# A change to a kernel

A Trainium2 kernel in raw Bass. Each change is traced through the code before it is run; then its result is given, and at the end why.

## The inputs

The reference program's inputs, by name, type and shape:

~~~text
x: float32 [2, 1024, 256]
ctx_512: float32 [2, 77, 128]
g_xattn: float32 [2]
g_ffn: float32 [2]
L0_xattn_Wq: float32 [256, 256]
L0_xattn_bq: float32 [256]
L0_xattn_Wk: float32 [128, 256]
L0_xattn_bk: float32 [256]
L0_xattn_Wv: float32 [128, 256]
L0_xattn_bv: float32 [256]
L0_ffn_w1: float32 [256, 1024]
L0_ffn_b1: float32 [1024]
L0_ffn_w2: float32 [1024, 256]
L0_ffn_b2: float32 [256]
L1_xattn_Wq: float32 [256, 256]
L1_xattn_bq: float32 [256]
L1_xattn_Wk: float32 [128, 256]
L1_xattn_bk: float32 [256]
L1_xattn_Wv: float32 [128, 256]
L1_xattn_bv: float32 [256]
L1_xattn_Wo: float32 [256, 256]
L1_xattn_bo: float32 [256]
L1_ffn_wg: float32 [256, 8]
L1_ffn_w1: float32 [8, 256, 1024]
L1_ffn_b1: float32 [8, 1024]
L1_ffn_w2: float32 [8, 1024, 256]
L1_ffn_b2: float32 [8, 256]
~~~

## The kernel

This version passes the check below. Parts that the changes do not touch are left out, as marked.

~~~python
from contextlib import ExitStack
import concourse.bass as bass
from concourse import mybir
F32 = mybir.dt.float32
F32R = mybir.dt.float32r
BF16 = mybir.dt.bfloat16
I32 = mybir.dt.int32
U32 = mybir.dt.uint32
ALU = mybir.AluOpType
ACT = mybir.ActivationFunctionType
AX_X = mybir.AxisListType.X
P = 128
# ... lines 13 to 21 left out
PIECES = [(0, 4), (4, 4), (8, 4), (12, 2), (14, 2)]
APPLY_AT, TURN_AT, COLUMNS_AT = {7: 0, 11: 1, 15: 2}, {8: 0, 12: 1, 16: 2}, {9: 0, 13: 1}
LAG, LAG_B = 3, 4
def bcast(ap, shape):
    return ap.to_broadcast(shape)
def flamingo_gated_two_layers(nc, x, ctx_512, g_xattn, g_ffn,
                              Wq0, bq0, Wk0, bk0, Wv0, bv0, w1_0, b1_0, w2_0, b2_0,
                              Wq1, bq1, Wk1, bk1, Wv1, bv1, Wo1, bo1, wg, w1, b1, w2, b2, out):
    B, S, D = x.shape
    KEYS, CD = ctx_512.shape[1:]
# ... lines 32 to 35 left out
    NC = NT // 4
    KD = D // P
    PAIRS = FF // (2 * P)
    HEADS, HD = 16, D // 16
# ... lines 40 to 45 left out
    NB_PAIRS = NC * PAIRS
    RING = 2 * PAIRS
    BLOCKS = [(0, 0, 2), (0, 2, 2)] + [(e, 0, 4) for e in range(1, NE - 1)] + [(NE - 1, 0, 2), (NE - 1, 2, 2)]
    INPUTS = [(0, 0, 2), (0, 2, 2)] + [(e, 0, 4) for e in range(1, NE)]
# ... lines 50 to 55 left out
    normed_rows = nc.dram_tensor("normed_rows", [TOK, D], F32).ap()
    normed_tiles = normed_rows.rearrange("(t p) d -> p t d", p=P)
    with ExitStack() as ctx:
        def sb(name, shape, dt=F32):
            return ctx.enter_context(nc.sbuf_tensor(name, shape, dt))
        def sem(name):
            return ctx.enter_context(nc.semaphore(name))
        xr = sb("residual", [P, NT, D])
        w_hi = sb("w_hi", [P, RING, 2, 2, 256], F32R)
        w_lo = sb("w_lo", [P, RING, 2, 2, 256], F32R)
        w_raw = sb("w_raw", [P, 2, 2, 2, 256])
        xn = sb("xn", [P, 2, 4, D])
        xT_hi = sb("xT_hi", [P, 2, KD, 512], F32R)
        xT_lo = sb("xT_lo", [P, 2, KD, 512], F32R)
        hT_hi = sb("hT_hi", [P, 4, 2, 512], F32R)
        hT_lo = sb("hT_lo", [P, 4, 2, 512], F32R)
        tmp = sb("tmp", [P, 8192])
        kv = sb("kv", [P, NE * D])
        Vblk = sb("Vblk", [P, KJ, 4, P + HH])
        wq_hi = sb("wq_hi", [P, KD, D], F32R)
        wq_lo = sb("wq_lo", [P, KD, D], F32R)
        wo = sb("wo", [P, KD, D])
        wg_raw = sb("wg_raw", [P, KD, NE])
        wg_hi = sb("wg_hi", [P, KD, NE], F32R)
        wg_lo = sb("wg_lo", [P, KD, NE], F32R)
        b2_bc = sb("b2_bc", [P, D])
        bo_bc = sb("bo_bc", [P, D])
        NBR = 4 + 8 + 8 * NE + 6
        biasT = sb("biasT", [P, NBR])
        ident = sb("ident", [P, P])
        tri = sb("tri", [P, P], BF16)
        tri_up = sb("tri_up", [P, P], BF16)
        ones_bf = sb("ones_bf", [P, P], BF16)
        ones_row = sb("ones_row", [P, P])
        gates = sb("gates", [P, 4])
        tg = sb("tg", [P, 4])
        minus_half = sb("minus_half", [P, 4])
        small = sb("small", [P, 32])
        soft = sb("soft", [P, 2, 3, 4])
        nmaxC = sb("nmaxC", [P, 2, HEADS])
# ... lines 96 to 101 left out
        src_idx = sb("src_idx", [P, SLOT_TILES], I32)
        dst_idx = sb("dst_idx", [P, SLOT_TILES], I32)
        PS = ctx.enter_context(nc.psum_tensor("PS", [P, 8, 512], F32))
# ... lines 105 to 124 left out
        wqT = take(0, KD, D)
        wq0_sb = take(0, KD, D)
        KT0 = take(0, KD, 2 * KEYS)
        wk0_sb = take(0, D)
        wv0_sb = take(0, D)
# ... lines 130 to 133 left out
        wq1_raw = take(0, KD, D)
# ... lines 135 to 138 left out
        wk1_sb = take(0, D)
        eAT = take(1, 512)
        V0 = take(1, 2, D)
        ctxT = take(0, 2, KEYS)
        V1 = take(1, 2, D)
        eA = take(1, 4, KEYS)
        KW = take(1, KD, 2, KEYS)
        wv1_sb = take(1, D)
        bv0_row = take(1, D)
# ... lines 148 to 156 left out
        conc = view(6080, 2, D)
        concT = view(6592, 2, KD, P)
        yC = view(7104, 2, D)
# ... lines 160 to 179 left out
        top = small_take(NT, NE)
# ... lines 181 to 189 left out
        iota_b = small_take(P // 2).bitcast(BF16)
        mask_bf = small_take(NE * NT).bitcast(BF16).rearrange("p (e k t) -> p e k t", e=NE, k=2)
        assert r_at[0] <= 6080
        onehotB = view(6080, 2048).bitcast(BF16).rearrange("p (q n) -> p q n", q=32)
        sel_tok = view(4096, 1024).bitcast(BF16).rearrange("p (q a n) -> p q a n", q=32, a=2)
        sel_gate = view(2048, 1536).bitcast(BF16).rearrange("p (q a n) -> p q a n", q=32, a=3)
        spare = Vblk[:, :, :, :].rearrange("p j a n -> p (j a n)")
        onehotA = spare[:, 0:1024].rearrange("p (q n) -> p q n", q=32)
        maskf, posall = [spare[:, a:a + 256].rearrange("p (e k t) -> p e k t", e=NE, k=2) for a in (1024, 1280)]
        gleft = spare[:, 1536:1568].rearrange("p (k t) -> p k t", k=2)
# ... lines 200 to 205 stand in the diff
        pick_row = w_hi[:, 5, :, :, :].rearrange("p a b c -> p (a b c)").rearrange("p (r n) -> p r n", n=P)
        bias_hl, bias_hi = w_hi[:, 6, 0, 0, 0:P], w_hi[:, 6, 0, 1, 0:P]
        gD = view(0, 2, 2, 512)
        yD = view(2048, 2, 4, D)
        tD = view(4096, 4, D)
        T = PS[:, 0:2, :]
        H = PS[:, 2:6, :].rearrange("p (s f) n -> p s f n", s=2)
        O = PS[:, 6:8, :].rearrange("p b (t d) -> p (b t) d", d=D)
        SA_pad = [PS[:, 2 + 2 * i, 0:4 * KP].rearrange("p (t n) -> p t n", t=4) for i in range(2)]
        SA = [s[:, :, 0:KEYS] for s in SA_pad]
# ... lines 216 to 218 left out
        O_last = PS[:, 1:2, 0:D]
# ... lines 220 to 262 left out
        late_split = sem("late_split")
# ... lines 264 to 270 left out
        tr_ready = sem("tr_ready")
# ... lines 272 to 291 left out
        hT_used = sem("hT_used")
        half_done = sem("half_done")
        o_free = sem("o_free")
# ... lines 295 to 351 left out
        def round_used(eng, r):
# ... lines 353 to 361 left out
            else:
                eng.wait_ge(hid_ready, NB_PAIRS + PAIRS * (r - NR + 1))
        def step_of(G):
            n, p = divmod(G, PAIRS)
            e, first, count = BLOCKS[n]
            r = NR + (n if e == 0 else e + 1)
            return e, p, first, count, r
# ... lines 369 to 377 left out
        def _(sp):
# ... lines 379 to 391 left out
            for_v0(gates[:, 0:2], g_xattn.partition_broadcast(P))
            for_v0(gates[:, 2:4], g_ffn.partition_broadcast(P))
# ... lines 394 to 399 left out
            for row in (0, 32):
                later(b1_rows[row:row + 8, :], rows(b1_0))
# ... lines 402 to 413 left out
                             b[256 * p:256 * p + 256, :].rearrange("(f p) d -> p f d", p=P)
                             ).then_inc(raw_loaded[u % 2], 16)
            def save(d):
                r = round_of(3, d)
                i, n = tiles_of(r)
                sp.wait_ge(x3_ready, i + n)
                sp.dma_start(out_tiles[:, i:i + n, :], xr[:, i:i + n, :]).then_inc(out_init, 16)
                sp.wait_ge(xn_ready, r + 1)
                sp.dma_start(normed_tiles[:, i:i + n, :], xn[:, r % 2, 0:n, :]).then_inc(xn_saved[r % 2], 16)
            load_unit(0)
            load_unit(1)
# ... lines 425 to 431 stand in the diff
                a, b = max(KEYS * h, P * j), min(KEYS * (h + 1), P * (j + 1))
                heads = slice(HD * h, HD * h + HD)
                sp.dma_start(Vblk[a - P * j:b - P * j, j, :, heads],
                             V1[a - KEYS * h:b - KEYS * h, :, :].rearrange("p b (m n) -> p (b m) n", m=KD)[:, :, heads]
                             ).then_inc(v1_placed, 16)
            sp.wait_ge(v1_copied, 1)
            sp.wait_ge(vblk_zeroed, 1)
            for j, h in PLACES:
                place_values(j, h)
            for u in range(2, 2 * PAIRS + 1):
                load_unit(u)
# ... lines 443 to 449 left out
            sp.dma_start(b2e_bc, b2.rearrange("e d -> (e d)").partition_broadcast(P)
# ... lines 451 to 456 left out
        def _(pool):
            def link(ins, n=[0]):
                n[0] += 1
                ins.then_inc(pool_chain, 1)
                pool.wait_ge(pool_chain, n[0])
# ... lines 462 to 477 left out
            pool.memset(ones_bf[:, :], 1.0).then_inc(consts_made, 1)
# ... lines 479 to 490 left out
            def low_parts(u, a=0, b=2):
                if a == 0:
                    pool.wait_ge(w_hi_ready, u + 1)
                ins = pool.tensor_tensor(w_lo[:, u % RING, a:b, :, :].rearrange("p a b c -> p (a b c)"),
                                         w_raw[:, u % 2, a:b, :, :].rearrange("p a b c -> p (a b c)"),
                                         w_hi[:, u % RING, a:b, :, :].rearrange("p a b c -> p (a b c)").bitcast(F32),
                                         ALU.subtract)
# ... lines 498 to 500 left out
            pool.tensor_tensor(pick_row, bcast(ident[:, 0:8].unsqueeze(2), [P, 8, P]),
                               bcast(ident[:, 32:40].unsqueeze(2), [P, 8, P]), ALU.add).then_inc(pick_ready, 1)
# ... lines 503 to 515 left out
            pool.wait_ge(hT_used, NB_PAIRS)
# ... lines 517 to 533 left out
            def gather(i):
# ... lines 535 to 538 left out
                pool.wait_ge(tr_ready, NR + i - 1)
                e, first, count = INPUTS[i]
                for j in range(count):
                    a = 4 * e + first + j
                    pool.indirect_dma_start(xn[:, (NR + i) % 2, j, :], None, normed_rows,
                                            bass.IndirectOffsetOnAxis(ap=src_idx[:, a:a + 1].bitcast(U32), axis=0),
                                            bounds_check=TOK - 1, oob_is_err=False).then_inc(gathered[i % 2][j], 16)
            def scatter(e):
# ... lines 547 to 550 left out
                for j in range(4):
                    a = 4 * e + j
                    pool.wait_ge(y_ready, a + 1)
                    pool.indirect_dma_start(out_rows,
                                            bass.IndirectOffsetOnAxis(ap=dst_idx[:, a:a + 1].bitcast(U32), axis=0),
                                            yD[:, e % 2, j, :], None, bounds_check=TOK - 1, oob_is_err=False,
                                            compute_op=ALU.add).then_inc(added, 16)
# ... lines 558 to 565 left out
        def _(act):
            def link(ins, n=[0]):
                n[0] += 1
                ins.then_inc(act_chain, 1)
                act.wait_ge(act_chain, n[0])
            def x_hi(r):
                act.wait_ge(tr_ready, r + 1)
# ... lines 573 to 575 left out
                act.activation(xT_hi[:, r % 2, :, 0:n], turned_bank(r)[:, :, 0:n], ACT.Copy).then_inc(xhi_ready, 1)
            def x_copy(r):
                act.wait_ge(tr_ready, r + 1)
                if r >= 2:
                    round_used(act, r - 2)
                act.activation((xT_even, xT_odd)[r % 2], T, ACT.Copy).then_inc(xlo_ready, 1)
            def high_parts(u):
# ... lines 583 to 585 left out
                if u >= RING:
                    v = u - RING
                    act.wait_ge(hT_used, NB_PAIRS if v < PAIRS else NB_PAIRS + v + 1)
                act.activation(w_hi[:, u % RING, :, :, :].rearrange("p a b c -> p (a b c)"),
                               w_raw[:, u % 2, :, :, :].rearrange("p a b c -> p (a b c)"),
                               ACT.Copy).then_inc(w_hi_ready, 1)
# ... lines 592 to 597 left out
            act.activation(ctxT, PS[:, 2, 0:2 * KEYS].rearrange("p (b k) -> p b k", b=2), ACT.Copy).then_inc(ctx_copied, 1)
            act.activation(biasT[:, 0:4], PS[:, 2, 256:260], ACT.Copy).then_inc(ctx_copied, 1)
            act.wait_ge(setup_psum, 2)
            act.activation(wqT, PS[:, 3, :].rearrange("p (k d) -> p k d", k=KD), ACT.Copy).then_inc(wqT_copied, 1)
# ... lines 602 to 609 left out
            act.activation(bq_hl, PS[0:33, 5, 0:2 * KEYS].rearrange("p (b k) -> p b k", b=2), ACT.Copy).then_inc(kw_copied, 1)
            act.activation(KW, PS[:, 6, 0:KD * 2 * KEYS].rearrange("p (m b k) -> p m b k", m=KD, b=2),
                           ACT.Copy).then_inc(kw_copied, 1)
# ... lines 613 to 616 left out
            act.activation(V1[0:KEYS, :, :], PS[0:KEYS, 7, :].rearrange("p (b d) -> p b d", b=2),
                           ACT.Copy).then_inc(v1_copied, 1)
# ... lines 619 to 625 left out
            def first_values():
                act.wait_ge(setup_psum, 5)
                act.wait_ge(tanh_ready, 1)
                act.activation(V0[0:KEYS, :, :], PS[0:KEYS, 6, :].rearrange("p (b d) -> p b d", b=2), ACT.Copy,
                               scale=tg[0:KEYS, 0:1]).then_inc(v0_copied, 1)
            def second_keys():
                act.wait_ge(setup_psum, 6)
                act.activation(biasT[:, 4:NBR], PS[:, 5, 320:320 + NBR - 4], ACT.Copy).then_inc(bias_copied, 1)
                act.wait_ge(bias_copied, 1)
                act.wait_ge(par_ready, 1)
                for h in range(2):
                    ins = act.activation(parbk[:, h, :], biasT[:, BK1:BK1 + KD], ACT.Copy, scale=par[:, h:h + 1])
                link(ins)
                for m in range(KD):
                    for h in range(2):
                        act.activation(Kpar[:, m, :, h, :], PS[:, 5, m * 2 * KEYS:(m + 1) * 2 * KEYS]
                                       .rearrange("p (b k) -> p b k", b=2), ACT.Identity, scale=par[:, h:h + 1],
                                       bias=parbk[:, h, m:m + 1]).then_inc(keys_placed, 1)
            for c in range(NC):
# ... lines 645 to 652 left out
                act.activation(eAT[0:KEYS, :], ATA[c % 2][0:KEYS, :], ACT.Copy).then_inc(a_trcopied, 1)
# ... lines 654 to 658 left out
            def apply(r):
                act.wait_ge(shift_ready, 1 if r < 2 * NC else 2)
                act.wait_ge(tr_ready, r - 1)
                c = ROUNDS[r][1]
                if r >= NC + 3:
                    act.wait_ge(x2_ready, r - NC - 2)
                for i in range(4):
                    ins = act.activation(xn[:, r % 2, i, :], xr[:, 4 * c + i, :], ACT.Identity,
                                         bias=shift_by[:, r % 4, i:i + 1], scale=rstd[:, r % NS, i:i + 1])
                ins.then_inc(xn_ready, 1)
            def to_grid(g):
                act.wait_ge(hid_ready, g + 1)
                if g >= 2:
# ... lines 672 to 677 stand in the diff
                    act.activation(qT[:, m, :], T[:, m, :], ACT.Identity,
                                   bias=biasT[:, BQ1 + m:BQ1 + m + 1]).then_inc(q_copied, 1)
            act.activation(small[:, 20:21], small[:, 16:17], ACT.Gelu)
            to_grid(0)
            for g in range(NB_PAIRS + 1):
                r = NC + g // PAIRS + 1
                if g < NB_PAIRS:
                    act.wait_ge(knot_ready, g + 1)
                    if g >= 2:
                        act.wait_ge(quant_ready, g - 1)
                    act.activation(g0B[:, g % 2, :, :], kB[:, g % 2, :, :], ACT.Gelu,
                                   bias=small[:, 16:17]).then_inc(gelu_ready, 1)
                    act.activation(kB[:, g % 2, :, :], kB[:, g % 2, :, :], ACT.Gelu,
                                   bias=small[:, 17:18]).then_inc(gelu_ready, 1)
                    if g + 1 < NB_PAIRS:
                        to_grid(g + 1)
                    if g == PAIRS:
                        act.wait_ge(bo_psum, 1)
                        act.activation(bo_bc[:, :], T[:, 0, 0:D], ACT.Copy).then_inc(bo_ready, 1)
                if g == NB_PAIRS:
                    copy_queries(0)
                if g >= 1:
                    k = g - 1
                    act.wait_ge(quant_ready, k + 1)
                    if k >= 4:
# ... lines 703 to 708 stand in the diff
                    if g % PAIRS == PAIRS - 1 and r < 2 * NC:
                        apply(r + 1)
            def copy_logits(c):
                act.wait_ge(lgT_ready, c + 1)
                if c >= 1:
                    act.wait_ge(lg_ready, c)
                n = P * PIECES[c][1]
                act.activation(lgT[0:NE, 0:n], logit_columns_bank(c)[:, 0:n], ACT.Copy).then_inc(lgT_copied, 1)
            for t in range(NT + 2):
                if 1 <= t <= NT:
# ... lines 719 to 722 left out
                    act.activation(eT[:, 0:4, :], AT0.rearrange("p (j n) -> p j n", j=4),
                                   ACT.Copy).then_inc(c_copA, 1)
                    act.wait_ge(c_trB, s + 1)
                    act.activation(eT[:, 4:8, :], AT1.rearrange("p (j n) -> p j n", j=4),
                                   ACT.Copy).then_inc(c_copB, 1)
                    act.wait_ge(c_trA, 2 * s + 2)
                    n = HK - (KJ - 1) * P
                    act.activation(eT[0:n, 8:10, :], AT0[0:n, 0:2 * P].rearrange("p (j n) -> p j n", j=2),
                                   ACT.Copy).then_inc(c_copA, 1)
# ... lines 732 to 739 left out
                    copy_logits(COLUMNS_AT[t])
                if t >= 2:
                    s = t - 2
                    act.wait_ge(c_ctr, s + 1)
                    act.activation(concT[:, s % 2, :, :], AT1[:, 0:256].rearrange("p (k n) -> p k n", k=2),
                                   ACT.Copy).then_inc(c_ctcopied, 1)
                if t == NT:
                    x_hi(round_of(3, 3))
                if t < NT:
                    for i, heads in enumerate((slice(0, 12), slice(12, 16))):
# ... lines 750 to 755 stand in the diff
                        high_parts(PAIRS + t // 2)
            copy_logits(2)
            copy_logits(3)
            x_hi(round_of(3, 4))
            copy_logits(4)
            act.wait_ge(rt_in, 1)
            act.activation(elog, elog, ACT.Exp).then_inc(rt_exp, 1)
            act.wait_ge(rt_consts, 5)
            act.wait_ge(rt_tile, 1)
            act.activation(sel_tok[:, :, 0, :], onehotA, ACT.Copy, scale=part1)
            for t in range(NT):
                tiles = slice(t, t + NT + 1, NT)
                ins = act.activation(sel_tok[:, tiles, 1, :], onehotA[:, tiles, :], ACT.Copy, scale=float(t))
# ... lines 769 to 771 left out
            for G in range(NG):
                e, p, _, n, _ = step_of(G)
                act.wait_ge(hid_ready, NB_PAIRS + G + 1)
                if G >= 2:
                    act.wait_ge(hlo_ready, NB_PAIRS + G - 1)
# ... lines 777 to 782 left out
                u = 2 * PAIRS + G - LAG - 1
# ... lines 784 to 786 left out
        def _(dve):
# ... lines 788 to 792 left out
            def link(ins):
                dve.wait_ge(dve_chain, mark(ins))
            def stats(r):
# ... lines 796 to 799 left out
                first, n = tiles_of(r)
                for i in range(n):
                    ins = dve.bn_stats(st[:, r % 2, i, :], xr[:, first + i, :])
# ... lines 803 to 806 left out
                dve.tensor_scalar(ve[:, r % NS, 0:n], mv[:, r % NS, 0:n, 1], LN_EPS, None,
                                  ALU.add).then_inc(var_ready, 1)
            def apply(r):
                dve.wait_ge(rstd_ready, r + 1)
                if r >= 2:
                    dve.wait_ge(tr_ready, r - 1)
                if saves_before(r):
                    dve.wait_ge(xn_saved[r % 2], 16 * saves_before(r))
                first, n = tiles_of(r)
                for i in range(n):
                    ins = dve.tensor_scalar(xn[:, r % 2, i, :], xr[:, first + i, :],
                                            mv[:, r % NS, i, 0:1], rstd[:, r % NS, i:i + 1],
                                            ALU.subtract, ALU.mult)
                ins.then_inc(xn_ready, 1)
            def x_lo(r):
                dve.wait_ge(xhi_ready, r - NC + 1)
                n = P * tiles_of(r)[1]
                dve.tensor_tensor(xT_lo[:, r % 2, :, 0:n], turned_bank(r)[:, :, 0:n], xT_hi[:, r % 2, :, 0:n].bitcast(F32),
                                  ALU.subtract).then_inc(xlo_ready, 1)
# ... lines 826 to 830 left out
            dve.tensor_reduce(par, headmask.rearrange("p (s h) -> p h s", h=2), AX_X, ALU.add).then_inc(par_ready, 1)
            dve.tensor_copy(Vblk[:, :, :, P:P + HH], bcast(rowmask.unsqueeze(2), [P, KJ, 4, HH]))
# ... lines 833 to 840 left out
            dve.tensor_tensor(bq_hl[32:33], PS[32:33, 5, 0:2 * KEYS].rearrange("p (b k) -> p b k", b=2),
                              bq_hl[32:33].bitcast(F32),
                              ALU.subtract).then_inc(bq_ready, 1)
            apply(1)
            def split_first_bias():
                dve.wait_ge(setup_loaded, 16 * N_LATER)
                dve.tensor_copy(bias_hl[0:8, :], b1_rows[0:8, :])
                link(dve.tensor_copy(bias_hi[32:40, :], b1_rows[32:40, :]))
                dve.tensor_tensor(bias_hl[32:40, :], b1_rows[32:40, :], bias_hi[32:40, :].bitcast(F32),
                                  ALU.subtract).then_inc(bias_split, 1)
            def split_queries():
                dve.wait_ge(query_loaded, 32)
                dve.tensor_copy(wq_hi[:, :, :], wq1_raw)
                link(dve.tensor_copy(wg_hi[:, :, :], wg_raw[:, :, :]))
                dve.tensor_tensor(wq_lo[:, :, :], wq1_raw, wq_hi[:, :, :].bitcast(F32), ALU.subtract)
                dve.tensor_tensor(wg_lo[:, :, :], wg_raw[:, :, :], wg_hi[:, :, :].bitcast(F32),
# ... lines 857 to 863 stand in the diff
                here = slice(r % 4, r % 4 + n)
                at = slice(r % NS, r % NS + n)
                dve.scalar_tensor_tensor(out=shift_by[:, here, :], in0=mv[:, at, :, 0], scalar=-1.0,
                                         in1=rstd[:, at, :], op0=ALU.mult, op1=ALU.mult).then_inc(shift_ready, 1)
            recip_at = []
            def attended(c):
                dve.wait_ge(a_pv, c + 1)
                dve.wait_ge(dve_chain, recip_at[c])
                for i in range(4):
                    t = 4 * c + i
                    dve.scalar_tensor_tensor(out=xr[:, t, :], in0=O[:, i, :], scalar=soft[:, c % 2, 2, i:i + 1],
                                             in1=xr[:, t, :], op0=ALU.mult, op1=ALU.add).then_inc(x1_ready, 1)
# ... lines 876 to 894 left out
            dve.wait_ge(late_split, 3)
            def segment(g):
# ... lines 897 to 900 left out
                dve.tensor_scalar(k.bitcast(I32), a.bitcast(I32), -STEP_UNITS, None,
                                  ALU.bitwise_and).then_inc(knot_ready, 1)
                dve.wait_ge(knot_ready, g + 1)
                offset_at[g % 2] = mark(dve.tensor_scalar(a.bitcast(I32), a.bitcast(I32), STEP_UNITS - 1, None,
                                                          ALU.bitwise_and))
            offset_at = [0, 0]
            def interpolate(g):
                k = kB[:, g % 2, :, :]
                dve.wait_ge(gelu_ready, 2 * (g + 1))
                dve.tensor_tensor(k, k, g0B[:, g % 2, :, :], ALU.subtract).then_inc(rise_ready, 1)
                dve.wait_ge(dve_chain, offset_at[g % 2])
                dve.wait_ge(rise_ready, g + 1)
                dve.scalar_tensor_tensor(out=k, in0=k, scalar=256.0 / STEP_UNITS, in1=aB[:, g % 2, :, :].bitcast(I32),
                                         op0=ALU.mult, op1=ALU.mult).then_inc(weighted, 1)
            def quantise(g):
                dve.wait_ge(weighted, g + 1)
                if g >= 2:
                    dve.wait_ge(hlo_ready, g - 1)
                dve.scalar_tensor_tensor(out=hB[:, g % 2, :, :].bitcast(I32), in0=g0B[:, g % 2, :, :], scalar=256.0,
                                         in1=kB[:, g % 2, :, :], op0=ALU.mult, op1=ALU.add).then_inc(quant_ready, 1)
            def low_half(g):
                dve.wait_ge(hhi_ready, g + 1)
                if g >= 4:
                    dve.wait_ge(hT_used, g - 3)
# ... lines 925 to 935 stand in the diff
                                         scalar=tg_unit,
                                         in1=xr[:, 4 * c:4 * c + 4, :], op0=ALU.mult,
                                         op1=ALU.add).then_inc(x2_ready, 1)
            def shift(t):
                dve.wait_ge(c_scores, 3 * t + 2)
                if t >= 2:
                    dve.wait_ge(c_trA, 2 * (t - 1))
                    dve.wait_ge(c_trB, t - 1)
                big = SC[:, 0:2, 0:6 * KEYS].rearrange("p b (h k) -> p b h k", k=KEYS)
                rest = SC[:, 2, 0:4 * KEYS].rearrange("p (h k) -> p h k", k=KEYS)
                mx = nmaxC[:, t % 2, :]
                dve.tensor_reduce(mx[:, 12:16], rest, AX_X, ALU.max, negate=True)
                dve.wait_ge(c_scores, 3 * t + 3)
                link(dve.tensor_reduce(mx[:, 0:12].rearrange("p (b h) -> p b h", b=2), big, AX_X, ALU.max,
                                       negate=True))
                dve.tensor_tensor(eC[:, t % 2, 0:12, :].rearrange("p (b h) k -> p b h k", b=2), big,
                                  bcast(mx[:, 0:12].rearrange("p (b h) -> p b h", b=2).unsqueeze(3),
                                        [P, 2, 6, KEYS]), ALU.add).then_inc(c_shift, 1)
                dve.tensor_tensor(eC[:, t % 2, 12:16, :], rest, bcast(mx[:, 12:16].unsqueeze(2), [P, 4, KEYS]),
                                  ALU.add).then_inc(c_shift, 1)
            for g in range(NB_PAIRS + LAG):
# ... lines 957 to 962 stand in the diff
                        x_lo(r)
                if 1 <= g <= NB_PAIRS:
                    interpolate(g - 1)
                if 2 <= g <= NB_PAIRS + 1:
                    low_half(g - 2)
                if g == 0:
                    stats(NC + 2)
                if g == 2:
                    shifts(NC + 2, 2)
                if 1 <= g <= NB_PAIRS:
# ... lines 973 to 989 stand in the diff
                rc = recC[:, s % 2, :].rearrange("p (m h) -> p m h", m=2)
                if s >= 2:
                    dve.wait_ge(c_ctr, s - 1)
                link(dve.reciprocal(rc, pv[:, :, P:P + HH]))
                dve.tensor_tensor(conc[:, s % 2, :].rearrange("p (m h d) -> p m h d", m=2, h=HH),
                                  pv[:, :, 0:P].rearrange("p m (h d) -> p m h d", h=HH),
                                  bcast(rc.unsqueeze(3), [P, 2, HH, HD]), ALU.mult).then_inc(c_conc, 1)
            def heads_residual(s):
                dve.wait_ge(c_wo, s + 1)
                y = yC[:, s % 2, :]
                dve.tensor_tensor(y, AT1[:, 256:512], bo_bc[:, :], ALU.add).then_inc(c_wofree, 1)
                dve.wait_ge(c_wofree, s + 1)
                dve.scalar_tensor_tensor(out=xr[:, s, :], in0=y, scalar=tg[:, 1:2], in1=xr[:, s, :],
                                         op0=ALU.mult, op1=ALU.add).then_inc(x3_ready, 1)
            def take_logits(c):
                dve.wait_ge(lg_ready, c + 1)
                first, n = PIECES[c]
                dve.tensor_copy(logits[:, first:first + n, :], logit_rows_bank(c)[:, 0:n, :]).then_inc(lg_copied, 1)
            def top_two(c):
                first, n = PIECES[c]
                here = slice(first, first + n)
                dve.wait_ge(lg_copied, c + 1)
                for t in range(first, first + n):
                    ins = dve.max(top[:, t, :], logits[:, t, :])
                link(ins)
                for t in range(first, first + n):
# ... lines 1016 to 1020 left out
                for k in range(2):
                    ins = dve.tensor_tensor(mask_bf[:, :, k, here].rearrange("p e t -> p t e"),
                                            bcast(ixf[:, k, here].unsqueeze(2), [P, n, NE]),
                                            bcast(iota_e.unsqueeze(1), [P, n, NE]), ALU.is_equal)
                return ins
            for t in range(NT + 2):
# ... lines 1027 to 1029 left out
                if t == 2:
                    ffn_residual(NC - 1)
# ... lines 1032 to 1056 left out
            def last_stats(r):
                first, n = tiles_of(r)
                dve.wait_ge(rstd_ready, r - NS + 1)
                for i in range(n):
                    if i == n - 1:
                        heads_residual(first + i)
                    dve.wait_ge(x3_ready, first + i + 1)
                    ins = dve.bn_stats(st[:, r % 2, i, :], xr[:, first + i, :])
# ... lines 1065 to 1068 left out
                dve.tensor_scalar(ve[:, r % NS, 0:n], mv[:, r % NS, 0:n, 1], LN_EPS, None,
                                  ALU.add).then_inc(var_ready, 1)
# ... lines 1071 to 1081 left out
            dve.tensor_tensor(elog, logits, bcast(top[:, :, 0:1], [P, NT, NE]), ALU.subtract).then_inc(rt_in, 1)
            dve.wait_ge(rt_rank, 2)
            link(dve.tensor_tensor_scan(posall.rearrange("p e k t -> p (e k t)"),
                                        notfirst.rearrange("p e s -> p (e s)"), PS[:, 5, 0:256], 0.0,
                                        ALU.mult, ALU.add))
            link(dve.tensor_tensor(maskf, posall, mask_bf[:, :, :, :], ALU.mult))
            link(dve.tensor_reduce(posk, maskf.rearrange("p e k t -> p (k t) e"), AX_X, ALU.add))
            mark(dve.tensor_scalar(expert_base, posk, float(CAP), 2.0 * NE * CAP, ALU.is_ge, ALU.mult))
            link(dve.tensor_scalar(al.bitcast(I32), posk, 1.0 / P, -(0.5 - 0.5 / P), ALU.mult, ALU.add))
            link(dve.scalar_tensor_tensor(out=expert_base, in0=ixf.rearrange("p k t -> p (k t)"), scalar=float(CAP),
                                          in1=expert_base, op0=ALU.mult, op1=ALU.add))
            mark(dve.scalar_tensor_tensor(out=bl, in0=al.bitcast(I32), scalar=-float(P), in1=posk, op0=ALU.mult,
                                          op1=ALU.add))
            link(dve.scalar_tensor_tensor(out=al, in0=al.bitcast(I32), scalar=float(P), in1=expert_base, op0=ALU.mult,
                                          op1=ALU.add))
            def rows_hot(part):
                here = slice(4 * part, 4 * part + 4)
                dve.tensor_tensor(onehotB.rearrange("p (k t) n -> p k t n", k=2)[:, :, here, :],
                                  bcast(bl.rearrange("p (k t) -> p k t", k=2)[:, :, here].unsqueeze(3), [P, 2, 4, P]),
                                  bcast(iota_b.unsqueeze(1).unsqueeze(1), [P, 2, 4, P]),
                                  ALU.is_equal).then_inc(rt_hot, 1)
            dve.tensor_tensor(onehotA, bcast(al.unsqueeze(2), [P, 32, 32]),
                              bcast(iota_a.unsqueeze(1), [P, 32, 32]), ALU.is_equal).then_inc(rt_tile, 1)
# ... lines 1105 to 1107 left out
            link(dve.tensor_reduce(sume, elog, AX_X, ALU.add))
            link(dve.reciprocal(sume, sume))
            link(dve.tensor_tensor(elog, elog, bcast(sume.unsqueeze(2), [P, NT, NE]), ALU.mult))
            dve.wait_ge(rt_slots, 1)
            link(dve.tensor_copy(posk, PS[:, 4, 0:32]))
            link(dve.scalar_tensor_tensor(out=posk, in0=PS[:, 4, 32:64], scalar=float(P), in1=posk,
                                          op0=ALU.mult, op1=ALU.add))
            dve.tensor_scalar(src_idx[:, :], posk, 1.0, -1.0, ALU.max, ALU.add).then_inc(idx_ready, 1)
            link(dve.tensor_scalar(scr_idx[:, 1, :], posk, 0.0, 2.0 * TOK, ALU.is_equal, ALU.mult))
            dve.wait_ge(idx_ready, 1)
            dve.tensor_tensor(dst_idx[:, :], src_idx[:, :], scr_idx[:, 1, :], ALU.add).then_inc(idx_ready, 1)
            for k in range(2):
                m = mask_bf[:, :, k, :].rearrange("p e t -> p t e")
                link(dve.tensor_tensor(maskf.rearrange("p e k t -> p k t e")[:, k, :, :], elog, m, ALU.mult))
                link(dve.tensor_reduce(gval[:, k, :], maskf.rearrange("p e k t -> p k t e")[:, k, :, :],
                                       AX_X, ALU.add))
            link(dve.tensor_tensor(sume, gval[:, 0, :], gval[:, 1, :], ALU.add))
            link(dve.tensor_scalar(sume, sume, GATE_EPS, None, ALU.max))
            link(dve.reciprocal(sume, sume))
            link(dve.tensor_tensor(gval, gval, bcast(sume.unsqueeze(1), [P, 2, NT]), ALU.mult))
            link(dve.tensor_scalar(gval, gval, tg[:, 3:4], None, ALU.mult))
            link(dve.tensor_copy(gate_bf[:, 0, :, :], gval))
            link(dve.tensor_tensor(gleft, gval, gate_bf[:, 0, :, :], ALU.subtract))
            link(dve.tensor_copy(gate_bf[:, 1, :, :], gleft))
            link(dve.tensor_tensor(gleft, gleft, gate_bf[:, 1, :, :], ALU.subtract))
            link(dve.tensor_copy(gate_bf[:, 2, :, :], gleft))
            x_lo(NR)
            def gate_selection(a):
                dve.tensor_tensor(sel_gate[:, :, a, :], onehotA,
                                  bcast(gate_bf[:, a, :, :].rearrange("p k t -> p (k t)").unsqueeze(2),
                                        [P, 32, 32]), ALU.mult).then_inc(rt_hot, 1)
            def split_hidden(G):
                k = NB_PAIRS + G
                n = P * step_of(G)[3]
                dve.wait_ge(e_gelu, 2 * (G + 1))
                dve.wait_ge(hT_used, k - 3)
                dve.tensor_copy(hT_hi[:, k % 4, :, 0:n], gD[:, G % 2, :, 0:n]).then_inc(hhi_ready, 1)
                dve.wait_ge(hhi_ready, k + 1)
                dve.tensor_tensor(hT_lo[:, k % 4, :, 0:n], gD[:, G % 2, :, 0:n],
                                  hT_hi[:, k % 4, :, 0:n].bitcast(F32), ALU.subtract).then_inc(hlo_ready, 1)
            def low_parts(u):
                dve.wait_ge(w_hi_ready, u + 1)
                dve.tensor_tensor(w_lo[:, u % RING, :, :, :].rearrange("p a b c -> p (a b c)"),
                                  w_raw[:, u % 2, :, :, :].rearrange("p a b c -> p (a b c)"),
                                  w_hi[:, u % RING, :, :, :].rearrange("p a b c -> p (a b c)").bitcast(F32),
                                  ALU.subtract).then_inc(w_lo_ready, 1)
            def expert_out(e, tiles, signal, count):
# ... lines 1155 to 1158 left out
                o = O_last if e == NE - 1 and tiles.start == 3 else O[:, tiles, :]
                dve.tensor_tensor(tD[:, tiles, :], o, bcast(b2e_bc[:, e, :].unsqueeze(1), [P, t, D]),
                                  ALU.add).then_inc(sum_ready, 1)
                dve.wait_ge(sum_ready, w + 1)
                for j in range(tiles.start, tiles.stop):
                    dve.tensor_scalar(yD[:, e % 2, j, :], tD[:, j, :], slot_gate[:, 4 * e + j:4 * e + j + 1],
                                      None, ALU.mult).then_inc(y_ready, 1)
                y_of.append(4 * e + tiles.stop)
            y_of = []
            def block_done(n):
                e, first, count = BLOCKS[n]
                if n == 0:
                    dve.wait_ge(b2e_loaded, 16)
                if e >= 2 and first == 0:
                    dve.wait_ge(added, 64 * (e - 1))
                used = NB_PAIRS + PAIRS * (n + 1)
                if n < len(BLOCKS) - 1:
                    expert_out(e, slice(first, first + count), hT_used, used)
                else:
                    expert_out(e, slice(2, 3), half_done, 1)
                    expert_out(e, slice(3, 4), hT_used, used)
            for G in range(NG + LAG):
                if G < NG:
# ... lines 1182 to 1186 left out
                    if G == 6:
                        dve.wait_ge(rt_slots, 2)
                        link(dve.tensor_copy(slot_gate[:, :], slot_sums[:, 64:96]))
                        link(dve.tensor_tensor(slot_gate[:, :], slot_gate[:, :], slot_sums[:, 32:64], ALU.add))
                        dve.tensor_tensor(slot_gate[:, :], slot_gate[:, :], slot_sums[:, 0:32], ALU.add).then_inc(gates_read, 1)
                    u = 2 * PAIRS + G - LAG - 1
                    if 3 * PAIRS <= u < (NE + 1) * PAIRS:
                        low_parts(u)
                if G >= LAG and (G - LAG) % PAIRS == PAIRS - 1:
                    block_done((G - LAG) // PAIRS)
        @block.tensor
        def _(pe):
            def split_mm(o, lhs, rhs, start, stop, skip=False):
                (lh, ll), (rh, rl) = lhs, rhs
                pe.matmul(o, lh, rh, start=start, stop=False, skip_group_check=skip)
                pe.matmul(o, lh, rl, start=False, stop=False, skip_group_check=skip)
                return pe.matmul(o, ll, rh, start=False, stop=stop, skip_group_check=skip)
            def transpose_x(r):
# ... lines 1205 to 1211 left out
                for i in range(tiles_of(r)[1]):
# ... lines 1213 to 1215 left out
                    for k in range(KD):
                        ins = pe.transpose(turned_bank(r)[:, k, P * i:P * i + P], xn[:, r % 2, i, P * k:P * k + P], ident[:, :])
                    if r == NR and i < 1:
                        keep_warm(3, 3)
                ins.then_inc(tr_ready, 1)
# ... lines 1221 to 1232 left out
            def keep_warm(bank, n):
                for _ in range(n):
                    pe.matmul(PS[:, bank, :].rearrange("p (a b) -> p a b", a=4), ones_bf[:, :],
                              bcast(ones_bf[:, :].unsqueeze(1), [P, 4, P]), start=True, stop=True)
# ... lines 1237 to 1243 left out
            for k in range(KD):
                for m in range(KD):
                    ins = pe.transpose(PS[:, 3, D * m + P * k:D * m + P * k + P], wq0_sb[:, k, P * m:P * m + P],
# ... lines 1247 to 1257 left out
            for k in range(KD):
                pe.matmul(PS[0:33, 5, 0:2 * KEYS], bcast(biasT[:, BQ0 + k:BQ0 + k + 1], [P, 33]), KT0[:, k, :],
# ... lines 1260 to 1267 left out
            def attend_scores(c):
# ... lines 1269 to 1274 left out
                pe.matmul(SA_pad[c % 2], ones_hl, bcast(bq_pad[:, b, :].unsqueeze(1), [33, 4, KP]),
                          start=True, stop=False, skip_group_check=True)
                for i in range(4):
                    for k in range(KD):
                        ins = pe.matmul(SA[c % 2][:, i, :], (xT_even, xT_odd)[c % 2][:, k, P * i:P * i + P],
                                        KW[:, k, b, :], start=False, stop=(i == 3 and k == KD - 1), skip_group_check=True)
# ... lines 1281 to 1288 left out
            def attend_values(c):
# ... lines 1290 to 1294 left out
                for i in range(4):
                    ins = pe.matmul(O[:, i, :], eAT[0:KEYS, P * i:P * i + P], V0[0:KEYS, c // (NC // 2), :],
                                    start=True, stop=True)
                ins.then_inc(a_pv, 1)
            def output_bias():
                pe.wait_ge(late_loaded, 48)
                T_free()
                pe.matmul(T[:, 0, 0:D], ones_row[0:1, :], bo_row[0:1, :], start=True, stop=False)
                for k in range(KD):
                    ins = pe.matmul(T[:, 0, 0:D], bcast(biasT[:, BV1 + k:BV1 + k + 1], [P, P]), wo[:, k, :],
# ... lines 1305 to 1307 left out
            for b in range(2):
                ins = pe.matmul(PS[0:KEYS, 7, D * b:D * b + D], ctxT[:, b, :], wv1_sb, start=True, stop=True)
# ... lines 1310 to 1313 left out
            pe.matmul(PS[0:KEYS, 6, :].rearrange("p (b d) -> p b d", b=2), ones_row[0:1, 0:KEYS],
                      bcast(bv0_row[0:1, :].unsqueeze(1), [1, 2, D]), start=True, stop=False, skip_group_check=True)
            for b in range(2):
                ins = pe.matmul(PS[0:KEYS, 6, D * b:D * b + D], ctxT[:, b, :], wv0_sb, start=False, stop=(b == 1),
                                skip_group_check=True)
# ... lines 1319 to 1329 left out
            def unit_of(g):
                if g < NB_PAIRS:
                    return g % PAIRS
                e, p = step_of(g - NB_PAIRS)[0:2]
                return (e + 1) * PAIRS + p
            def hidden(g):
                if g < NB_PAIRS:
                    r, first, n = NC + g // PAIRS, 0, 4
                else:
                    _, _, first, n, r = step_of(g - NB_PAIRS)
                    first -= INPUTS[r - NR][1]
# ... lines 1341 to 1343 left out
                if 2 <= g < NB_PAIRS:
                    pe.wait_ge(grid_ready, g - 1)
                elif g >= NB_PAIRS + 2:
                    pe.wait_ge(e_gelu, 2 * (g - NB_PAIRS - 1))
# ... lines 1348 to 1350 left out
                for f in range(2):
                    if g < NB_PAIRS:
                        pe.matmul(H[:, g % 2, f, :].rearrange("p (a b) -> p a b", a=4),
                                  bias_hl, bcast(pick_row[:, 2 * (g % PAIRS) + f, :].unsqueeze(1), [P, 4, P]),
                                  start=True, stop=False)
                    for k in range(KD):
                        w = [a[:, u % RING, 0, k, P * f:P * f + P] for a in (w_hi, w_lo)]
                        ins = split_mm(H[:, g % 2, f, 0:P * n], w, xT(r, k, P * first, P * n), k == 0 and g >= NB_PAIRS,
                                       k == KD - 1)
                ins.then_inc(hid_ready, 1)
            def project(g):
                u = unit_of(g)
                n, p = divmod(g, PAIRS)
                pe.wait_ge(hlo_ready, g + 1)
                if p == 0 and 0 < n <= NC:
# ... lines 1366 to 1371 stand in the diff
                    for f in range(2):
# ... lines 1373 to 1379 stand in the diff
                        ins.then_inc(half_done, 1)
                ins.then_inc(hT_used, 1)
            def queries_of(c):
                pe.wait_ge(xlo_ready, round_of(2, c) + 1)
                T_free()
                for m in range(KD):
                    for k in range(KD):
                        w = [a[:, k, P * m:P * m + P] for a in (wq_hi, wq_lo)]
                        ins = split_mm(T[:, m, :], w, xT(round_of(2, c), k), k == 0, k == KD - 1)
                ins.then_inc(q_ready, 1)
                queries[0] += 1
# ... lines 1391 to 1405 left out
            for g in range(NB_PAIRS + LAG_B):
                if g == NB_PAIRS:
                    pe.wait_ge(late_split, 1)
                    queries_of(0)
                if g == NB_PAIRS + 2:
                    pe.wait_ge(keys_placed, 4)
                    pe.wait_ge(q_copied, KD)
                    pe.wait_ge(grid_ready, NB_PAIRS)
                    for i in range(3):
                        scores(0, i)
                if g < NB_PAIRS:
# ... lines 1417 to 1467 left out
            for t in range(1, NT + 2):
# ... lines 1469 to 1481 left out
                if 1 <= t <= NT:
                    pe.wait_ge(c_exp, 2 * s + 2)
                    if s == 0:
                        pe.wait_ge(o_free, NC)
# ... lines 1486 to 1507 left out
                if 1 <= t <= NT:
# ... lines 1509 to 1514 left out
                    for q, jj in enumerate(ORDER):
# ... lines 1516 to 1523 left out
                        ins = pe.matmul(pv[:, m, :], eT[0:n, q, :], Vblk[0:n, j, 2 * b + m, :],
                                        start=(q == 0), stop=(q == 2 * KJ - 1), skip_group_check=True)
# ... lines 1526 to 1552 left out
            pe.matmul(PS[:, 5, 0:256], ones_bf[:, :], marks, start=True, stop=False)
# ... lines 1554 to 1574 left out
            for G in range(NG + LAG):
                if G < NG:
                    hidden(NB_PAIRS + G)
# ... lines 1578 to 1583 left out
                if G >= LAG:
                    project(NB_PAIRS + G - LAG)
# ... lines 1586 to 1605 left out
~~~

## The check

Each version is built for the chip and then run in the instruction-level simulator with its race detector on. The run must end, and the outputs must be finite and agree with the reference within bounds. A version can fail by a data race, a semaphore race, a deadlock, NaN or inf, wrong values, a read of memory that it has not written, or a refusal by the build. The simulator fills memory that was never written with NaN and refuses most reads of bytes that still belong to an earlier tile.

## Change 1, to the kernel above

~~~diff
--- before.py
+++ after.py
@@ -200,6 +200,8 @@
         gate_bf = spare[:, 1568:1616].bitcast(BF16).rearrange("p (a k t) -> p a k t", a=3, k=2)
         b2e_bc = kv[:, 0:NE * D].rearrange("p (e d) -> p e d", e=NE)
         tg_unit = small[:, 19:20]
+        b2_hl, ones_b2 = w_lo[0:33, 7, 0, 0, :], w_lo[0:33, 7, 0, 1, 0:P]
+        b2_raw = b2_bc[0:33, :]
         ones_hl, bq_pad = w_hi[0:33, 7, 0, 0, 0:P], w_hi[0:33, 7, 0, 1, 0:2 * KP]
         bq_pad = bq_pad.rearrange("p (b k) -> p b k", b=2)
         bq_hl = bq_pad[:, :, 0:KEYS]
@@ -425,7 +427,7 @@
             for dst, src in ((wq1_raw, Wq1), (wg_raw[:, :, :], wg)):
                 sp.dma_start(dst, src.rearrange("(k p) e -> p k e", p=P)).then_inc(query_loaded, 16)
             for dst, src in ((wo[:, :, :], Wo1.rearrange("(k p) e -> p k e", p=P)),
-                             (b2_bc[:, :], b2_0.partition_broadcast(P)),
+                             (b2_raw, b2_0.partition_broadcast(33)),
                              (bo_row[0:1, :], bo1.rearrange("(r p) -> r p", r=1))):
                 sp.dma_start(dst, src).then_inc(late_loaded, 16)
             def place_values(j, h):
@@ -672,6 +674,10 @@
                     act.wait_ge(weighted, g - 1)
                 act.activation(aB[:, g % 2, :, :], H[:, g % 2, :, :], ACT.Identity,
                                bias=small[:, 18:19]).then_inc(grid_ready, 1)
+            def ffn_output(c):
+                act.wait_ge(hT_used, PAIRS * (c + 1))
+                act.wait_ge(tr_ready, NC + c + 2)
+                act.activation(xn[:, (c + 1) % 2, :, :].bitcast(I32), O, ACT.Copy, scale=256.0).then_inc(o_free, 1)
             def copy_queries(c):
                 act.wait_ge(q_ready, c + 1)
                 for m in range(KD):
@@ -703,6 +709,8 @@
                         act.wait_ge(hT_used, k - 3)
                     act.activation(hT_hi[:, k % 4, :, :], hB[:, k % 2, :, :].bitcast(I32), ACT.Copy,
                                    scale=2.0 ** -8).then_inc(hhi_ready, 1)
+                if g % PAIRS == 2 and PAIRS < g < NB_PAIRS:
+                    ffn_output(g // PAIRS - 1)
                 if g < NB_PAIRS:
                     if g % PAIRS == 0:
                         x_hi(r)
@@ -750,6 +758,8 @@
                         act.wait_ge(c_shift, 2 * t + 1 + i)
                         act.activation(eC[:, t % 2, heads, :], eC[:, t % 2, heads, :], ACT.Exp, scale=HD ** -0.5
                                        ).then_inc(c_exp, 1)
+                    if t == 0:
+                        ffn_output(NC - 1)
                     if t == 1:
                         act.wait_ge(hT_used, NB_PAIRS)
                     if t % 2 == 1:
@@ -857,7 +867,12 @@
                                   ALU.subtract).then_inc(late_split, 1)
             def output_units():
                 dve.wait_ge(late_loaded, 48)
-                dve.tensor_scalar(b2_bc[:, :], b2_bc[:, :], 256.0, None, ALU.mult).then_inc(late_split, 1)
+                dve.memset(ones_b2.bitcast(F32), 0.0)
+                link(dve.tensor_copy(b2_hl, b2_raw))
+                for row in (0, 32):
+                    dve.tensor_copy(ones_b2[row:row + 1, :], ones_bf[row:row + 1, :])
+                dve.tensor_tensor(b2_hl[32:33, :], b2_raw[32:33], b2_hl[32:33, :].bitcast(F32),
+                                  ALU.subtract).then_inc(late_split, 1)
                 dve.tensor_scalar(tg_unit, tg[:, 2:3], 2.0 ** -8, None, ALU.mult).then_inc(late_split, 1)
             def shifts(r, n):
                 dve.wait_ge(rstd_ready, r + n)
@@ -925,11 +940,6 @@
                 dve.scalar_tensor_tensor(out=hT_lo[:, g % 4, :, :], in0=hB[:, g % 2, :, :].bitcast(I32),
                                          scalar=2.0 ** -8, in1=hT_hi[:, g % 4, :, :].bitcast(F32),
                                          op0=ALU.mult, op1=ALU.subtract).then_inc(hlo_ready, 1)
-            def ffn_output(c):
-                dve.wait_ge(hT_used, PAIRS * (c + 1))
-                dve.wait_ge(tr_ready, NC + c + 2)
-                dve.scalar_tensor_tensor(out=xn[:, (c + 1) % 2, :, :].bitcast(I32), in0=O, scalar=256.0, in1=bcast(b2_bc[:, :].unsqueeze(1), [P, 4, D]),
-                                         op0=ALU.mult, op1=ALU.add).then_inc(o_free, 1)
             def ffn_residual(c):
                 dve.wait_ge(o_free, c + 1)
                 dve.scalar_tensor_tensor(out=xr[:, 4 * c:4 * c + 4, :], in0=xn[:, (c + 1) % 2, :, :].bitcast(I32),
@@ -957,6 +967,8 @@
                 r = NC + g // PAIRS + 1
                 if g < NB_PAIRS:
                     segment(g)
+                    if g % PAIRS == PAIRS - 1 and g > PAIRS:
+                        ffn_residual(g // PAIRS - 1)
                     if g == 0:
                         attended(NC - 1)
                     if g % PAIRS == 1:
@@ -973,17 +985,12 @@
                     quantise(g - 1)
                     if g == 1:
                         stats(NC + 3)
-                    if g % PAIRS == 2 and g > PAIRS:
-                        ffn_output(g // PAIRS - 1)
-                        ffn_residual(g // PAIRS - 1)
                 if g == NB_PAIRS + 2:
                     shift(0)
                 if g == 2 * PAIRS:
                     stats(2 * NC)
                 if g == 2 * PAIRS + 2:
                     shifts(2 * NC, 1)
-                if g == NB_PAIRS + LAG - 1:
-                    ffn_output(NC - 1)
             def normalise(s):
                 dve.wait_ge(c_pv, s + 1)
                 pv = PV.rearrange("p (m n) -> p m n", m=2)
@@ -1366,6 +1373,11 @@
                     pe.wait_ge(o_free, n)
                 elif p == 0 and n > NC:
                     pe.wait_ge(sum_ready, sums_in_front(n - NC))
+                if p == 0 and g < NB_PAIRS:
+                    pe.wait_ge(late_split, 2)
+                    for half in range(2):
+                        pe.matmul(O[:, 2 * half:2 * half + 2, :], ones_b2, bcast(b2_hl.unsqueeze(1), [33, 2, D]),
+                                  start=True, stop=False, skip_group_check=True)
                 tile, count = step_of(g - NB_PAIRS)[2:4] if g >= NB_PAIRS else (0, 4)
                 alone = g >= NB_PAIRS + NG - PAIRS
                 for i in range(tile, tile + count):
@@ -1373,7 +1385,7 @@
                         a = P * (i - tile)
                         h = [t[:, g % 4, f, a:a + P] for t in (hT_hi, hT_lo)]
                         w = [a[:, u % RING, 1, f, :] for a in (w_hi, w_lo)]
-                        first = p == 0 and f == 0 and (i % 2 == 0 or alone)
+                        first = p == 0 and f == 0 and (i % 2 == 0 or alone) and g >= NB_PAIRS
                         last = p == PAIRS - 1 and f == 1 and (i % 2 == 1 or alone)
                         ins = split_mm(O_last[:, 0, :] if alone and i == 3 else O[:, i, :], h, w, first, last, skip=True)
                     if i == 2 and g == NB_PAIRS + NG - 1:
~~~

### Trace

1. Hunks in order.
- Names: `b2_hl` = `w_lo[0:33, 7, 0, 0, :]`, `ones_b2` = `w_lo[0:33, 7, 0, 1, 0:P]`, `b2_raw` = `b2_bc[0:33, :]`.
- SP: the b2_0 load covers 33 partitions; still 16 on `late_loaded`.
- ACT: new `ffn_output(c)`, reading O (banks 6, 7), writing `xn[:, (c + 1) % 2]` as int32, incrementing `o_free`.
- ACT loop: calls at g % PAIRS == 2, and at t == 0 for NC-1.
- DVE `output_units`: memset, copies and a subtract replace the scaling; `late_split` still gets two.
- DVE: `ffn_output` removed; `ffn_residual` moved to g % PAIRS == PAIRS-1; the call at g == NB_PAIRS+LAG-1 removed.
- PE `project`: a wait on `late_split` 2 and two bias matmuls with start; `first` is false for dense steps.

2. Constants. `pick_row` has 8 rows indexed by `2 * (g % PAIRS) + f`, and is one ring slot (2*2*256 = 1024 = 8*128). `rows(b1_0)` also fills 8 rows, so PAIRS = 4 and RING = 8. The 16-tile schedule (PIECES sum to 16 tiles) gives NT = 16, NC = 4, NB_PAIRS = 16.

3. Who else owns `w_lo` slot 7? Dense units 0..3 use slots 0..3. Unit 7 is the first in slot 7. Its `high_parts(PAIRS + t // 2)` comes at t = 7, and ACT passed `act.wait_ge(hT_used, NB_PAIRS)` at t = 1. Any low part of unit 7 waits for `w_hi_ready` 8, hence for hT_used 16, hence for project(15). The last dense bias matmul, at project(12), is before that. The unit's write therefore follows every read of the bias. An earlier scratch use of this slot would stand in left-out lines; none is printed.

4. Are all 33 rows written? The DMA fills `b2_raw` rows 0..32, and DVE waits `late_loaded` 48. `tensor_copy(b2_hl, b2_raw)` fills 33 rows of 256. The memset zeros `ones_b2` on 33 rows; rows 0 and 32 then become 1.0 from `ones_bf`. Row 32 of `b2_hl` becomes raw minus high, after `link` on the copy. The product is 1*hi + 0*(rows 1..31, finite) + 1*lo = b2. The memset and the row copies overlap on one engine; the Trainium skill describes the Vector queue as strict FIFO, and the link on the later copy stands between them. That link waits for an instruction behind the memset, so the overwrite is ordered.

5. Operand rules. The subtract has both SBUF inputs starting at partition 32, the same quadrant. `ones_b2` rows begin at 0 and 32. The bias output `O[:, 2*half:2*half+2, :]` is 2*256 = 512 fp32, one bank, which is the limit. K = 33 from partition 0 matches `ones_hl`. The zeros are written through a float32 view and read as F32R; zero needs no rounding. ACT may read PSUM across two banks, as the copy of T does, and writes SBUF here, so the PSUM write-dtype rule does not apply. The ACT conversion of fp32 to int32 replaces the DVE one; whether both round alike the Trainium skill does not say, and 256.0 with `tg_unit` = tg/256 keeps the scale. The bias is now inside O, multiplied by the same 256.

6. Does `late_split` 2 really cover the bias? One increment comes from `split_queries`, then the subtract, then `tg_unit`, all on DVE. PE's existing `late_split` 1 before `queries_of(0)` needs the query split to be the first. If the order were reversed, 2 would still cover the subtract. The call lines are left out, but DVE has `late_split` 3 before the first segment, and project(0) needs hlo_ready 1 from DVE at g = 2. So the wait cannot block, and the `ones_b2` copies, earlier on DVE, are also done. `ones_bf` is made by Pool at setup; the wait that gives it to DVE is left out.

7. Accumulation flags. At p == 0 the matmul per bank has start, clearing that bank's bits on all four quadrants and setting them on all 512 columns. All later dense matmuls have start False and accumulate. The old start on even i must be off, otherwise it would erase the bias; `and g >= NB_PAIRS` does that. Expert steps keep theirs. The last i odd still carries stop for each bank.

8. Is O free when the bias is written? For n = 1..3, `pe.wait_ge(o_free, n)` precedes it. For n = 0, hlo_ready 1 comes at DVE g = 2, after `attended(NC - 1)` at g = 0 has read O. Closed.

9. Deadlock in the loop, c = 0. ACT g = 6: gelu(6), to_grid(7), hT_hi k = 5, then `ffn_output(0)` waits hT_used 4 and tr_ready 6. project(3) is at PE g = 7; it needs hidden(7) (grid_ready 6) and hlo_ready 4 (DVE g = 5, from hhi_ready 4 at ACT g = 4). None needs ACT past g = 6. DVE g = 7: segment(7) needs grid_ready 8, given by to_grid(7) before the block; then `ffn_residual(0)` waits o_free 1. ACT g = 7: knot_ready 8 comes from segment(7); to_grid(8) needs weighted 7, issued by DVE after the residual. `apply(7)` then waits x2_ready 1, given at DVE g = 7. No cycle.

10. Middle and last trips. c = 1: ACT g = 10 waits hT_used 8 (PE g = 11; hidden(11) needs grid_ready 10), DVE g = 11, apply(8) needs x2_ready 2. c = 2: ACT g = 14, hT_used 12 at PE g = 15, DVE g = 15. PE project(8) waits o_free 2 and project(12) o_free 3, both from ACT g = 10 and 14. `stats(8)` at DVE g = 8 still follows residual(0) at g = 7.

11. c = 3: ACT t = 0, after the exps, waits hT_used 16 (PE g = 19) and tr_ready 9 (round 8, applied at ACT g = 11). The exps need shift(0) at DVE g = 18, whose scores come at PE g = 18. PE t = 1 waits o_free 4 before the first values; c_exp 2 is already behind. DVE takes residual(3) at t = 2, after o_free 4. No cycle on the printed lines.

12. xn slots. ffn_output(0) writes slot 1 after round 5 is turned; apply(7) overwrites it after x2_ready 1. ffn_output(1) writes slot 0 after round 6; apply(8) waits x2_ready 2. ffn_output(2) writes slot 1 after round 7; (3) writes slot 0 after round 8. In the old order slot 0 was held from DVE g = 18 to t = 2; the new window starts at o_free 4 and ends at the same read, so a printed overwrite between them does not exist. `o_free` now has one incrementing engine, ACT, so no mixed increments arise.

13. Weighing. The riskiest new access is the bias held in `w_lo` slot 7 until project(12); the hT_used 16 wait in front of unit 7 closes it. The next is ACT blocking on hT_used while PE needs grids, closed because the grids that PE needs up to that hT_used (grid_ready 6 for c = 0) are issued on ACT before the call. Remaining doubt lies in left-out uses of the slot and the int32 conversion on ACT. The forecast is that the version passes.

Verdict before the run: it passes the check (chance of passing: 82 in 100).

### Result

The version passed the check.

## Why change 1 passed

A near version was refused by the build:

~~~text
AssertionError: ran out of SBUF while allocating tensor dst_idx (dt.int32[128, 32]); need 128B, have 0B (base=229344, top=229344)
  line 1615, in kernel: flamingo_gated_two_layers(nc, *args, out)
  line 105, in flamingo_gated_two_layers: dst_idx = sb("dst_idx", [P, SLOT_TILES], I32)
  line 60, in sb: return ctx.enter_context(nc.sbuf_tensor(name, shape, dt))
~~~

From that version to this one (the hunks that bear on the fault; 7 others are left out):

~~~diff
--- before.py
+++ after.py
@@ -79,7 +79,5 @@
         wg_hi = sb("wg_hi", [P, KD, NE], F32R)
         wg_lo = sb("wg_lo", [P, KD, NE], F32R)
-        b2_raw = sb("b2_raw", [33, D])
-        b2_hl = sb("b2_hl", [33, D], F32R)
-        ones_b2 = sb("ones_b2", [33, P], F32R)
+        b2_bc = sb("b2_bc", [P, D])
         bo_bc = sb("bo_bc", [P, D])
         NBR = 4 + 8 + 8 * NE + 6
@@ -203,4 +201,6 @@
         b2e_bc = kv[:, 0:NE * D].rearrange("p (e d) -> p e d", e=NE)
         tg_unit = small[:, 19:20]
+        b2_hl, ones_b2 = w_lo[0:33, 7, 0, 0, :], w_lo[0:33, 7, 0, 1, 0:P]
+        b2_raw = b2_bc[0:33, :]
         ones_hl, bq_pad = w_hi[0:33, 7, 0, 0, 0:P], w_hi[0:33, 7, 0, 1, 0:2 * KP]
         bq_pad = bq_pad.rearrange("p (b k) -> p b k", b=2)
~~~

The easiest place to break was storage for the bias operands. `b2_hl, ones_b2 = w_lo[0:33, 7, 0, 0, :], w_lo[0:33, 7, 0, 1, 0:P]` and `b2_raw = b2_bc[0:33, :]` add no allocation.

The near version declared `b2_raw`, `b2_hl` and `ones_b2` as tensors of 33 partitions: 1024 + 1024 + 512 = 2560 bytes per partition, against 1024 for `b2_bc`. That is 1536 bytes more. Its message says that `dst_idx` needs 128B and has 0B at base 229344. The 33-row shape saves nothing, because the allocator reserves those bytes on all 128 partitions. Without the extra 1536, the base before `dst_idx` would be 227808, and its 128 bytes fit.

Borrowing slot 7 holds because its first weight unit is unit 7. ACT passes `act.wait_ge(hT_used, NB_PAIRS)` at t == 1 and issues `high_parts` for unit 7 at t == 7. The low part waits for `w_hi_ready`. The last bias read, in project(12), is then over. In `project`, `and g >= NB_PAIRS` keeps the first dense product from erasing the bias.

The deciding rule, the SBUF limit, comes from the message. The near version was refused while it was being built, so its 7 other hunks, which are not shown, were never tested by a run.

The trace in hindsight. The forecast was right. Step 3 decided it: slot 7 is free until hT_used reaches 16. Step 7 closed the accumulation flags, and steps 9 to 11 the waits. The trace did not mention that the aliases also avoid the 1536 bytes that broke the near version; with `b2_bc` kept, this version needed no sum.

Steps 3, 6 and 12 rest partly on left-out lines: other scratch uses of slot 7, the wait that gives `ones_bf` to DVE, and later writes of `xn`. The pass settles these for the checker. It also settles that the int32 conversion on ACT stays within the check's bounds, left open in step 5; it settles nothing about the chip's rounding.

To carry over. When a change adds small operands to a nearly full SBUF, count their bytes per partition whatever their row count. If they are placed in a ring slot instead, find the slot's first real unit and the wait that holds its write behind the last borrowed read.
